# A change to a kernel

A Trainium2 kernel in raw Bass. Each change is traced through the code before it is run; then its result is given, and at the end why.

## The inputs

The reference program's inputs, by name, type and shape:

~~~text
x: float32 [3125, 128]
src: int32 [100000]
dst: int32 [100000]
edge_type_200: int32 [100000]
edge_weight1: float32 [100000, 1]
L0_gnn_V1: float32 [8, 128, 128]
L0_gnn_comp1: float32 [200, 8]
L0_gnn_loop1: float32 [128, 128]
L0_gnn_bias1: float32 [128]
L0_gnn_V2: float32 [8, 128, 128]
L0_gnn_comp2: float32 [200, 8]
L0_gnn_loop2: float32 [128, 128]
L0_gnn_bias2: float32 [128]
L1_gnn_W1: float32 [128, 128]
L1_gnn_b1: float32 [128]
L1_gnn_W2: float32 [128, 128]
L1_gnn_b2: float32 [128]
~~~

## The kernel

This version passes the check below. Parts that the changes do not touch are left out, as marked.

~~~python
from contextlib import ExitStack
import concourse.bass as bass
import numpy as np
from concourse import mybir
ALU = mybir.AluOpType
ACT = mybir.ActivationFunctionType
AX = mybir.AxisListType
F32, F16, BF16, I32, U8 = mybir.dt.float32, mybir.dt.float16, mybir.dt.bfloat16, mybir.dt.int32, mybir.dt.uint8
P = 128
N, D, E, R, NB = 3125, 128, 100000, 200, 8
GROUPS = -(-N // P)
LAST_ROWS = N - (GROUPS - 1) * P
TILES = 784
# ... lines 14 to 24 left out
UNIT_AT.update({at: QUADS + 5 + i for i, at in enumerate(((22, 1), (22, 2), (22, 3), (23, 0), (23, 1), (23, 2), (23, 3), (24, 0), (24, 1)))})
# ... lines 26 to 31 left out
SLOTS_RING = 8
RING = SLOTS_RING * CHUNK
CHUNKS = TILES // CHUNK
CPG = 4
# ... lines 36 to 40 left out
MARGIN = CN + 2
# ... lines 42 to 51 left out
PICKED = 22 * CPG
# ... lines 53 to 56 left out
ET = 8
ET_CHUNKS = TILES // ET
# ... lines 59 to 70 left out
class Chain:
    def __init__(self, eng, sem, base=0):
        self.eng, self.sem, self.at, self.count = eng, sem, base, 0
    def link(self, ins):
        self.at, self.count = self.at + 1, self.count + 1
        ins.then_inc(self.sem, 1)
        self.eng.wait_ge(self.sem, self.at)
# ... lines 78 to 371 left out
class Coefficients:
    def __init__(self, nc, io, t, ctx, name):
# ... lines 374 to 380 left out
        self.onehot_ready, self.product_done, self.coef_ready = sem("onehot_ready"), sem("product_done"), sem("coef_ready")
# ... lines 382 to 387 left out
    def make_onehot(self, eng, m, quarter_m, s):
        after(eng, self.product_done, m - 1)
# ... lines 390 to 394 left out
    def multiply(self, eng, m, s):
# ... lines 396 to 401 left out
        ins.then_inc(self.product_done, 1)
    def scale(self, eng, m, slot=None):
        eng.wait_ge(self.product_done, m + 1)
# ... lines 405 to 438 left out
    def hold(self, act, sem, value):
        if isinstance(value, int) and value <= 0:
            return
        act.wait_ge(sem, value)
        act.sem_inc(self.sem_passed, 1)
# ... lines 444 to 498 left out
        out = t.S[0][:, bass.ds(g, 1), :, :].rearrange("p a b c -> p (a b) c")
        s.activation(out, self.parts[:, :, :], ACT.Copy).then_inc(self.parts_kept, 1)
        if rows_dram is not None:
            self.hold(act, self.parts_kept, 2 * (g + 1))
            act.dma_start(rows_dram[bass.ds(g * P, P), :], one(t.HP[0], g)).then_inc(self.rows_out, 16)
    def dve_x(self, dve, g):
        t, v = self.t, self.nc.vector
        self.k = Chain(dve, self.chain, 8 * g)
        after(dve, self.xs_kept, g)
        dve.wait_ge(self.out_done, g + 1)
        v.tensor_tensor(self.xs[:, :], self.bank(g)[:, 0:P], one(t.X, g), ALU.add).then_inc(self.xs_ready, 1)
        dve.wait_ge(self.xs_ready, g + 1)
        self.k.link(v.bn_stats(self.stats[:, :], self.xs[:, :]))
        dve.sem_inc(self.sem_passed, 1)
        self.k.link(v.bn_aggr(self.mv[:, :], self.stats[:, :]))
        v.tensor_scalar(self.roots[:, 0:1], self.mv[:, 1:2], EPS, None, ALU.add)
        v.tensor_scalar(self.roots[:, 1:2], t.deg[:, bass.ds(g, 1)], 1.0, None, ALU.add).then_inc(self.var_ready, 1)
    def dve_norm(self, dve, g):
        t, v, k = self.t, self.nc.vector, self.k
        dve.wait_ge(self.sd_ready, g + 1)
        k.link(v.reciprocal(self.roots[:, :], self.roots[:, :]))
        v.tensor_scalar(t.dinv[:, bass.ds(g, 1)], self.roots[:, 1:2], 1.0, None, ALU.mult)
        k.link(v.tensor_scalar(self.r[:, :], self.xs[:, :], self.mv[:, 0:1], self.roots[:, 0:1], ALU.subtract, ALU.mult))
        v.tensor_scalar(self.hn[:, :], self.r[:, :], 0.0, None, ALU.max).then_inc(self.hn_ready, 1)
    def dve_parts(self, dve, g):
        t, v, k = self.t, self.nc.vector, Chain(dve, self.chain, 8 * g + 4)
        after(dve, self.parts_kept, g if self.in_chunks else 2 * g)
        dve.wait_ge(self.w1_done, g + 1)
        k.link(v.tensor_scalar(self.hp[:, :], self.bank(g)[:, P:2 * P], self.roots[:, 1:2], None, ALU.mult))
        split(v, k, self.hp, self.r, self.parts, self.parts_ready)
        assert self.k.count == 4 and k.count == 4
def split(v, k, whole, r, parts, done):
    k.link(v.tensor_scalar(parts[:, 0, :], whole[:, :], 1.0, None, ALU.mult))
    k.link(v.tensor_tensor(r[:, :], whole[:, :], parts[:, 0, :], ALU.subtract))
    k.link(v.tensor_scalar(parts[:, 1, :], r[:, :], 1.0, None, ALU.mult))
    v.tensor_tensor(parts[:, 2, :], r[:, :], parts[:, 1, :], ALU.subtract).then_inc(done, 1)
def relational_layer(nc, io, t, layer, rows_in, rows_out):
    name = f"rel{layer}"
    with ExitStack() as ctx:
        sb = lambda n, s, d: ctx.enter_context(nc.sbuf_tensor(f"{name}_{n}", s, d))
        sem = lambda n: semaphore(nc, t, ctx, f"{name}_{n}")
        ps = lambda n: ctx.enter_context(nc.psum_tensor(f"{name}_{n}", [P, 512], F32))
        idx = [sb(f"idx{i}", [P, n * CHUNK], I32) for i, n in enumerate((2, 2, 4))]
        C = [sb(f"C{i}", [P, CHUNK, NB, TW], F32) for i in range(2)]
        ZT = [sb(f"ZT{i}", [P, NB, ZW], F32) for i in range(2)]
        fin = Finish(nc, t, ctx, name, layer, whole=False)
        ps_z = [ps("ps_z0"), ps("ps_z1")]
        idx_ready = sem("idx_ready")
        ring_even, ring_odd = t.first_in if layer == 0 else (sem("ring_even"), sem("ring_odd"))
        consts_ready, match_ready, c_ready = sem("consts_ready"), sem("match_ready"), sem("c_ready")
        z_done, edges_done, zt_kept = sem("z_done"), sem("edges_done"), sem("zt_kept")
        passed = sem("waits_passed")
        ring = t.ring
        keys, nodes, lows = t.ps_c[:, 0:KEYS], t.ps_c[:, 0:TW], t.ps_c[:, 0:P]
        match = [t.ps_c[:, 256 + i * CHUNK * TW:256 + (i + 1) * CHUNK * TW].rearrange("p (i w) -> p i w", w=TW) for i in range(2)]
        node_ids = t.ps_c[:, 384:384 + SRC_BLOCKS]
        if layer == 0:
            M = [sb(f"M{i}", [P, CHUNK, KEYS], BF16) for i in range(2)]
            lo = [sb(f"lo{i}", [P, CHUNK, P], BF16) for i in range(2)]
            A = [sb(f"A{i}", [P, SRC_BLOCKS, ZW], F16) for i in range(2)]
            ps_a = [ps("ps_a0"), ps("ps_a1")]
            m_ready, m_free, a_done, a_kept = sem("m_ready"), sem("m_free"), sem("a_done"), sem("a_kept")
            deg_done, deg_kept, a_out = sem("deg_done"), sem("deg_kept"), sem("a_out")
            deg_sum, deg_summed = sb("deg_sum", [P, P], F32), sem("deg_summed")
            co = Coefficients(nc, io, t, ctx, name)
            sources, ps_p = 2, [ps("ps_p")]
        else:
            ps_early = t.carried[1]
            early_in, row_in = [sem(f"early_in{s}") for s in range(2)], sem("root_row_in")
            early_done, early_kept = sem("early_done"), sem("early_kept")
            root_row = sb("root_row", [P, QUAD * P], F32)
            roots, roots_t = t.norm[:, 5 * P:5 * P + GROUPS], t.norm[0:GROUPS, 0:P]
            plus_ready, root_ready, roots_turned, roots_kept, roots_out = (sem(n) for n in ("plus_ready", "root_ready", "roots_turned", "roots_kept", "roots_out"))
            sources, ps_p = SOURCES, [ps("ps_p0"), t.carried[0]]
            fin.ps_last = ps_p[PICKED % 2]
        src_row, pick = [sb(f"src_row{i}", [P, P], I32) for i in range(sources)], sb("pick", [P, SRC_BLOCKS, P], BF16)
        h_parts = sb("h_parts", [P, SRC_BLOCKS, 3, P], BF16)
        h_rest = t.dst[:, 0:SPLIT_GROUPS * P].rearrange("p (g n) -> p g n", n=P)
        src_in = [sem(f"src_row_in{i}") for i in range(sources)]
        split_chain, split_done = sem("split_chain"), sem("split_done")
# ... lines 579 to 584 stand in the diff
            eng.wait_ge(s, value)
            eng.sem_inc(passed, 1)
        def groups(eng, body):
            for g in range(4):
                body(g, g % 2)
            ends = (FIRST_EARLY, STATIC) if layer else (GROUPS - 3,)
            for begin, end in zip((4,) + ends, ends):
                loop[0] = begin
                with eng.Fori(begin // 2, end // 2) as pair:
                    for parity in range(2):
                        body(pair * 2 + parity, parity)
            for g in range(ends[-1], GROUPS):
                body(g, g % 2)
        def chunks_of(g):
            return CHUNKS - (GROUPS - 1) * CPG if is_group(g, GROUPS - 1) else CPG
        def makes(g, j):
            return layer == 0 and not (isinstance(g, int) and g * CPG + j + AHEAD >= ET_CHUNKS)
        loop = [0]
        def unit_of(g, j):
            if layer == 0:
                return None
            if isinstance(g, int):
                return UNIT_AT.get((g, j))
            return g - FIRST_EARLY if loop[0] == FIRST_EARLY and j == 2 else None
        def blocks_of(u):
            first = u // QUADS * PASS if isinstance(u, int) else 0
            return first, first + PASS
        def bank(b, n):
            return b[:, 0:n * CN].rearrange("p (a n) -> p a n", n=CN)
        def half_bank(b):
            return b[:, 0:SRC_BLOCKS * HN].rearrange("p (a n) -> p a n", n=HN)
        def first_picks(c):
            return isinstance(c, int) and FIRST_PICK <= c < END_PICK and c % 2 == 1
        def number(g, j):
            return 2 * g - 2 + j // 2
        def gathers(s, late=False):
            return CHUNK if late else CHUNK - (1 if layer == 1 else s % 2)
        def landings(half, s, late=False):
            if layer == 1 and late:
                return PICKED // 2 * (gathers(s) * 16) + (half - PICKED // 2) * (CHUNK * 16)
            if layer == 0 and s % 2 == 1:
                return half * (CHUNK * 16) if isinstance(half, int) and half < 3 else half * (gathers(s) * 16) + 2 * 16
            return half * (gathers(s) * 16)
        @block.gpsimd
        def _(pool):
            g_ = nc.gpsimd
            def stage(which, c):
# ... lines 632 to 644 stand in the diff
                    hold(pool, idx_ready, m * 3 + (s // 2 - 2))
                if not is_end and s in (0, 2, 6):
                    stage({0: 1, 2: 2, 6: 0}[s], c + 2)
                which, start = (s // 2, s % 2) if s < 4 else (2, s - 4)
                for i in range(gathers(s, late)):
                    if isinstance(c, int) and c * CHUNK + i >= GATHERED:
                        break
                    if i == HALF:
                        half_way(c)
                    n = start * CHUNK + i
                    g_.indirect_dma_start(ring[:, s * CHUNK + i, :], None, rows_in,
                                          bass.IndirectOffsetOnAxis(ap=idx[which][:, n:n + 1], axis=0)).then_inc(landed, 16)
            def ahead_of(c, h):
                if layer == 0:
                    begun = {(5, 0): 1, (5, 1): 3, (6, 0): 5, (6, 1): 6, (7, 0): 7, (7, 1): 8}
                    hold(pool, co.product_done, begun.get((c, h), 0))
                elif c == 3:
                    hold(pool, split_done, 4 + h)
                elif c >= 4 and h == 1:
                    hold(pool, picked, 2 * c - 4)
                elif c >= 4:
                    hold(pool, picked if c == 4 else edges_done, 2 if c == 4 else c - 4)
            for c in range(FIRST_TILES // CHUNK if layer == 0 else 0, SLOTS_RING):
                landed = (ring_even, ring_odd)[c % 2]
                hold(pool, landed, landings(c // 2, c))
                if c == SLOTS_RING - 2:
                    stage(0, SLOTS_RING)
                for i in range(c * CHUNK, c * CHUNK + gathers(c)):
                    if i % HALF == 0:
                        ahead_of(c, i // HALF % 2)
                    g_.indirect_dma_start(ring[:, i, :], None, rows_in, bass.IndirectOffsetOnAxis(ap=t.idx[:, i:i + 1], axis=0))\
                      .then_inc(landed, 16)
            rounds = CHUNKS // SLOTS_RING
            with pool.Fori(1, PICKED // SLOTS_RING if layer else rounds) as m:
                for s in range(SLOTS_RING):
                    chunk(m, s)
            if layer == 1:
                for s in range(SLOTS_RING):
                    chunk(PICKED // SLOTS_RING, s, late=True)
            for s in range(CHUNKS % SLOTS_RING):
                chunk(rounds, s, is_end=True, late=layer == 1)
        if layer == 0:
            @block.sync
            def _(sp):
                for m in range(AHEAD):
                    co.load(sp, m, m % 4)
                def load_sources(g, j):
                    k, s = number(g + 1, j), j // 2
                    after(sp, pick_ready, 2 * k - 2)
                    rows = io["src"].rearrange("(a n) -> a n", a=1)
                    sp.dma_start(src_row[s][:, :], rows[:, bass.ds((g * CPG + (CPG + j)) * (CHUNK * P) + (CHUNK - 1) * P, P)].to_broadcast([P, P]))\
                      .then_inc(src_in[s], 16)
                def store_slab(q, parity):
                    sp.dma_start(t.A_dram[bass.ds(q, 1), :, :].rearrange("a p (b n) -> (a p) b n", n=P),
                                 A[parity][:, :, MARGIN:MARGIN + P]).then_inc(a_out, 16)
                def group(g, parity):
                    for j in range(chunks_of(g)):
                        if makes(g, j):
                            co.load(sp, g * CPG + (j + AHEAD), (j + AHEAD) % 4)
                        if j % 2 == 1 and not (isinstance(g, int) and not first_picks((g + 1) * CPG + j)):
                            load_sources(g, j)
                        if j == 1 and not is_group(g, 0):
                            sp.wait_ge(a_kept, (g * CPG + 1) * 2)
                            store_slab(g - 1, 1 - parity)
                groups(sp, group)
                sp.wait_ge(a_kept, HALVES)
                store_slab(GROUPS - 1, (GROUPS - 1) % 2)
                sp.wait_ge(a_out, 16 * GROUPS)
        else:
            @block.sync
            def _(sp):
                def load_sources(k, s):
                    after(sp, pick_ready, 2 * (k - (SOURCES - 1)))
                    rows = io["src"].rearrange("(a n) -> a n", a=1)
                    sp.dma_start(src_row[s][:, :], rows[:, bass.ds(k * (CHUNK * P) + (CHUNK - 1) * P, P)].to_broadcast([P, P]))\
                      .then_inc(src_in[s], 16)
                def load_early(u, s):
                    b0, b1 = blocks_of(u)
                    q = u % QUADS if isinstance(u, int) else u
                    n = quad_slabs(q)
# ... lines 725 to 731 left out
                def group(g, parity):
                    for j in range(chunks_of(g)):
                        c = g * CPG + j
                        if not (isinstance(c, int) and c + (SOURCES - 1) >= PICKED):
# ... lines 736 to 754 left out
        def _(dve):
            v = nc.vector
            if layer == 0:
# ... lines 758 to 760 left out
                for m in range(AHEAD):
                    co.make_onehot(dve, m, m // 4, m % 4)
                    if m:
                        co.scale(dve, m - 1, m - 1)
# ... lines 765 to 777 left out
            def weigh(c, s, slot=0):
                after(dve, edges_done, c - 1)
                if layer == 0:
                    dve.wait_ge(co.coef_ready, c + 1)
# ... lines 782 to 795 left out
            def make_pick(c, s, turn, halves=(0, 1)):
                for h in halves:
# ... lines 798 to 800 left out
                    after(dve, picked, 2 * c + (h - 1))
# ... lines 802 to 804 left out
            def keep_picked(c, s, slot):
                dve.wait_ge(picked, 2 * c + 2)
# ... lines 807 to 836 left out
            def group(g, parity):
                is_first, is_last = is_group(g, 0), is_group(g, GROUPS - 1)
                for j in range(chunks_of(g) if layer == 0 or not is_last else 0):
                    c, s = g * CPG + j, j % 2
                    if makes(g, j):
                        co.make_onehot(dve, c + AHEAD, g + (j + AHEAD) // 4, (j + AHEAD) % 4)
                    if layer == 0:
# ... lines 844 to 849 left out
                        if j % 2 == 0:
                            behind = (g, 1) if j == 2 else (g - 1, 3)
                            if not (isinstance(g, int) and not first_picks(c - 1)):
                                keep_picked(number(*behind), 0, (parity * CPG + j - 1) % SLOTS_RING * CHUNK + CHUNK - 1)
# ... lines 854 to 863 left out
                    picks_on = layer == 1 and not (isinstance(c, int) and c + 2 >= PICKED)
                    if picks_on:
                        make_pick(c + 2, (j + 2) % SOURCES, g + (j + 2) // SOURCES, (0,))
                    if layer == 1 and not (isinstance(c, int) and c + 1 >= PICKED):
                        keep_picked(c + 1, 1 - s, (parity * CPG + j + 1) % SLOTS_RING * CHUNK + CHUNK - 1)
# ... lines 869 to 873 left out
                    if layer == 0 and not (isinstance(c, int) and c + AHEAD - 1 >= ET_CHUNKS):
                        co.scale(dve, c + (AHEAD - 1), (parity * CPG + j + AHEAD - 1) % COEF_RING)
# ... lines 876 to 903 left out
        def _(pe):
# ... lines 905 to 908 left out
            if layer == 0:
                for m in range(AHEAD):
                    co.multiply(pe, m, m % 2)
# ... lines 912 to 930 left out
            def sum_slab(c, s, at):
                keyed = lambda s, i: M[s][:, i, :].rearrange("p (a w) -> p a w", w=TW)
                half_at = (at[0:HALF], at[PE_ROW:PE_ROW + HALF])
                for h in range(2):
# ... lines 935 to 937 left out
                    if h == 0:
                        if not (isinstance(c, int) and c == 0):
                            ins = m_.matmul(into[:, :, 0:1], lo[1 - s][:, CHUNK - 1, :], keyed(1 - s, CHUNK - 1)[:, :, bass.ds(at[CHUNK + 1], 1)],
# ... lines 941 to 943 left out
                    else:
                        m_.matmul(into[:, :, 0:1], lo[s][:, HALF - 1, :], keyed(s, HALF - 1)[:, :, bass.ds(at[PE_ROW + HALF], 1)],
# ... lines 946 to 950 left out
            def sum_edges(g, c, j, at):
# ... lines 952 to 955 left out
                late = layer == 1 and isinstance(c, int) and c >= PICKED
# ... lines 957 to 976 left out
            def pick_rows(c, s):
                after(pe, row_ready, c - 1)
                for h, (b0, n) in enumerate(PICK_HALVES):
# ... lines 980 to 983 left out
                    ins.then_inc(picked, 1)
            def pick_sixth(c, k, which):
# ... lines 986 to 994 left out
                if which == 2:
                    ins.then_inc(picked, 1)
# ... lines 997 to 1004 left out
            def group(g, parity):
                is_first, is_last = is_group(g, 0), is_group(g, GROUPS - 1)
                for j in range(chunks_of(g) if layer == 0 or not is_last else 0):
# ... lines 1008 to 1017 left out
                    at = [pe.snap(r, min_val=0, max_val=limit) for r, limit in zip(regs + half_regs, limits)]
# ... lines 1019 to 1022 left out
                    if layer == 0:
                        sum_slab(c, j % 2, at)
# ... lines 1025 to 1030 left out
                    if makes(g, j):
                        co.multiply(pe, c + AHEAD, j % 2)
                    if picks_here:
                        pick_sixth(nth, j, 1)
                    if layer == 1 and not (isinstance(c, int) and c + 1 >= PICKED):
# ... lines 1036 to 1038 left out
                    s, n = sum_edges(g, c, j, at)
                    first = (parity * CPG + j) * CHUNK
                    for i in range(n):
                        if layer == 1 and i == CHUNK - 1 and not (isinstance(c, int) and c >= PICKED):
# ... lines 1043 to 1047 left out
                        ins = m_.matmul(bank(ps_z[s], NB)[:, :, bass.ds(at[i], TW)], ring[:, first + i, :], C[s][:, i, :, :],
                                        start=False, stop=(i == n - 1))
                    ins.then_inc(z_done, 1)
                    if not (isinstance(c, int) and c == CHUNKS - 1):
                        next_bank(c, s)
                        m_.matmul(bank(ps_z[1 - s], NB)[:, :, 0:1], ring[:, first + CHUNK - 1, :], C[s][:, CHUNK - 1, :, bass.ds(at[CHUNK], 1)],
                                  start=False, stop=False).then_inc(edges_done, 1)
# ... lines 1055 to 1069 left out
            if layer == 1:
                q, parity = GROUPS - 1, (GROUPS - 1) % 2
                places = [[pe.snap(r, min_val=0, max_val=MAX_AT if i < CHUNK else TW - 1) for i, r in enumerate(end)] for end in ends]
                def last_edges(j):
# ... lines 1074 to 1079 left out
                    if j == 0:
                        next_bank(c, s)
                        m_.matmul(bank(ps_z[1 - s], NB)[:, :, 0:1], ring[:, first + CHUNK - 1, :], C[s][:, CHUNK - 1, :, bass.ds(places[j][CHUNK], 1)],
                                  start=False, stop=False).then_inc(edges_done, 1)
# ... lines 1084 to 1109 left out
        def _(act):
# ... lines 1111 to 1113 left out
            def places(g, j, parity, at):
                copies = [(parity, at[0])]
                if j == 0 and not is_group(g, 0):
                    copies.append((1 - parity, at[1]))
                if j == CPG - 1 and not is_group(g, GROUPS - 1):
                    copies.append((1 - parity, at[1]))
                return copies
            def spread_slab(g, j, parity, at, h):
# ... lines 1122 to 1126 left out
                for into, column in places(g, j, parity, at):
                    ins = s_.activation(A[into][:, :, bass.ds(column, HN)], half_bank(ps_a[h]), ACT.Copy)
                ins.then_inc(a_kept, 1)
            def spread(g, j, parity, at, s):
# ... lines 1131 to 1134 left out
                for into, column in places(g, j, parity, at):
# ... lines 1136 to 1149 left out
            def group(g, parity):
                is_first, is_last = is_group(g, 0), is_group(g, GROUPS - 1)
                for j in range(chunks_of(g)):
# ... lines 1153 to 1156 left out
                    at = [act.snap(r, min_val=0, max_val=MARGIN + P) for r in regs + half_regs]
                    if layer == 0:
                        spread_slab(g, j, parity, at[2:4], 0)
                        spread_slab(g, j, parity, at[4:6], 1)
                    if layer == 1 and j == 0 and not (isinstance(g, int) and g < 2):
                        fin.act_hnT(act, g - 2)
                    spread(g, j, parity, at, s)
# ... lines 1164 to 1378 left out
    def hold(self, act, sem, value):
        if isinstance(value, int) and value <= 0:
            return
        act.wait_ge(sem, value)
        act.sem_inc(self.passed, 1)
# ... lines 1384 to 1388 left out
        hold = lambda sem, value: self.hold(act, sem, value)
# ... lines 1390 to 1423 left out
def any_order_coefficients(nc, io, t):
    with ExitStack() as ctx:
        co = Coefficients(nc, io, t, ctx, "any_coef")
        block = ctx.enter_context(nc.Block())
        def chunks(eng, step):
            for m in range(4):
                step(m, 0, m)
            with eng.Fori(1, ET_CHUNKS // 4) as four:
                for s in range(4):
                    step(four * 4 + s, four, s)
            for m in range(ET_CHUNKS // 4 * 4, ET_CHUNKS):
                step(m, m // 4, m % 4)
        @block.sync
        def _(sp):
            chunks(sp, lambda m, quarter_m, s: co.load(sp, m, s))
        @block.tensor
        def _(pe):
            chunks(pe, lambda m, quarter_m, s: co.multiply(pe, m, s % 2))
        @block.vector
        def _(dve):
            def step(m, quarter_m, s):
                co.make_onehot(dve, m, quarter_m, s)
                co.scale(dve, m)
# ... lines 1447 to 1707 left out
def kernel(**inputs):
# ... lines 1709 to 1714 left out
    for name in _INS:
        a = _np.ascontiguousarray(inputs[name])
        arrays[f"in_{name}_dram"] = a
        io[name] = nc.dram_tensor(f"in_{name}_dram", a.shape, _mybir.dt.from_np(a.dtype), kind="ExternalInput").ap()
# ... lines 1719 to 1722 left out
~~~

## The check

Each version is built for the chip and then run in the instruction-level simulator with its race detector on. The run must end, and the outputs must be finite and agree with the reference within bounds. A version can fail by a data race, a semaphore race, a deadlock, NaN or inf, wrong values, a read of memory that it has not written, or a refusal by the build. The simulator fills memory that was never written with NaN and refuses most reads of bytes that still belong to an earlier tile.

## Change 1, to the kernel above

~~~diff
--- before.py
+++ after.py
@@ -579,6 +579,7 @@
         pick_ready, picked, row_ready = sem("pick_ready"), sem("picked"), sem("row_ready")
         block = ctx.enter_context(nc.Block())
         AHEAD = 6
+        LEAD = 4
         def hold(eng, s, value):
             if isinstance(value, int) and value <= 0:
                 return
@@ -632,13 +633,14 @@
                 n = (2, 2, 4)[which] * CHUNK
                 g_.tensor_copy(idx[which][:, :], t.idx[:, bass.ds(c * CHUNK, n)]).then_inc(idx_ready, 1)
             def half_way(c):
+                at = c - LEAD
                 if layer == 0:
-                    hold(pool, co.product_done, c)
+                    hold(pool, co.product_done, at + (AHEAD + 1) if not (isinstance(c, int) and at + (AHEAD + 1) > ET_CHUNKS) else ET_CHUNKS)
                 else:
-                    hold(pool, picked, 2 * c - 10 if not (isinstance(c, int) and 2 * c - 10 > 2 * PICKED) else 2 * PICKED)
+                    hold(pool, picked, 2 * at + 4 if not (isinstance(c, int) and at + 2 > PICKED) else 2 * PICKED)
             def chunk(m, s, is_end=False, late=False):
                 c = m * SLOTS_RING + s
-                hold(pool, edges_done, c - (SLOTS_RING - 1))
+                hold(pool, edges_done, c - LEAD)
                 landed = (ring_even, ring_odd)[s % 2]
                 hold(pool, landed, landings(m * (SLOTS_RING // 2) + s // 2, s, late))
                 if s in (0, 2, 4):
~~~

### Trace

1. Hunks in order.
 - Hunk 1 adds the constant `LEAD = 4` beside `AHEAD = 6`, for both layers.
 - Hunk 2, `half_way`: adds `at = c - LEAD`. Layer 0's threshold on `product_done` goes from `c` to `c + 3`, capped at `ET_CHUNKS`. Layer 1's threshold on `picked` goes from `2c - 10` to `2c - 4`, capped at `2 * PICKED`.
 - Hunk 2, `chunk`: the `edges_done` threshold goes from `c - 7` to `c - 4`. No buffer, bank, shape or index changes; only Pool's waits before gathers into `ring` do.

2. Constants. N=3125 gives GROUPS=25. TILES=784 and ET=8 give ET_CHUNKS=98. `coef_ready >= c + 1` and `makes` pair coefficient chunk and ring chunk one to one, so CHUNK is 8 and CHUNKS is 98. The last group has 98-96=2 chunks. PICKED is 88. `rounds` is 12, with a tail of 2.

3. Is a ring slot still free when overwritten? Chunk c takes the slot of c-8. PE increments `edges_done` once per chunk after its ring matmuls, so the old `c - 7` meant chunks 0..c-8 were finished. The new `c - 4` means 0..c-5 are finished. At c=8, Pool waits for 4, where 1 was enough. The new value implies the old one on every trip, so the overwrite is still covered. The late chunks of layer 1 also gather the last tile, which DVE's `keep_picked` filled for c-8; PE read it before the same increment.

4. Can the stronger `edges_done` wait close a cycle? At c=8, PE must finish chunk 3, gathered before the dynamic loop. At c=50, chunk 45 must finish, and its gathers precede chunk 50 in Pool's order. At c=97, the value is 93, so chunk 92 must finish. Increments stop at 97 (chunks 0..96), because layer 0 excludes `c == CHUNKS - 1` and layer 1's `last_edges` increments only for `j == 0`. The value 93 is reachable.

5. Half-way wait, layer 0. PE first runs six multiplies, then at step p runs `co.multiply(pe, p + AHEAD, ...)` before `sum_edges` and before the ring matmuls of p. Hence `product_done` reaches p+7 inside step p. For c, the value c+3 is reached in step c-4. At c=8 it is 11, multiply 10, PE step 4, needing finished ring chunks only up to 3. At c=50 it is 53, in step 46. Neither needs the second half of chunk c.

6. Upper end in layer 0: a dynamic c is never capped, so does it ask for more than 98? The loop ends at m=11, s=7, c=95, value exactly 98. Multiply 97 runs in step 91, where `makes` sees 91+6=97 < 98. The tail values 99 and 100 are both capped to 98. No value is out of reach.

7. Does DVE need Pool's later chunks to feed those multiplies? `make_onehot` waits for `product_done >= m - 1`; for m=c+2 that is c+1, from PE step c-6. `keep_picked` in layer 0 fills the tile of the preceding chunk, with sources loaded by SP. `weigh` waits on `edges_done >= c - 1` of its own chunk and on coefficients. None of these printed waits names a gather four or more chunks ahead.

8. Half-way wait, layer 1. DVE's step p keeps the picks of p+1 and waits for `picked >= 2(p+1) + 2 = 2p + 4`. With p = c-4 that is exactly 2c-4. PE's matching branch `c + 1 >= PICKED` stands before `sum_edges`; its body is left out. At c=8 the value is 12, picks through chunk 5. At c=87, the last dynamic trip, it is 170, below 176. For c=88, 89, 90 it is 172, 174, 176; from 91 the condition `at + 2 > PICKED` caps it at 176. The final pick belongs to PE step 86, and c=90 has already waited for chunk 85, so the step is reachable.

9. Prologue handover. Layer 1's `ahead_of` already uses `edges_done >= c - 4` and `picked >= 2c - 4` for c=5..7, so c=8 continues it. Layer 0's last value is 8 at (7, 1), reached in PE step 1 on chunk 0's rows.

10. Did the old waits order the `idx` rewrites or the landing counts? At s=6 `idx[0]` is rewritten. The even landing wait there covers s=0, and the odd one at s=5 covers s=1. Both `hold(pool, landed, ...)` lines are untouched. Each `hold` still adds one to `passed`, except for integers at or below zero; the changed values are all positive, so the count of increments is unchanged.

11. Expressions: `c - LEAD` and `2 * at + 4` are the affine kind used before; with m from 1 the smallest value is 4. `LEAD` is defined before the closures run.

12. Weighing: every wait is stronger and reachable, so the only real danger is deadlock. The riskiest is layer 0's uncapped c=95 wait for 98, closed by `co.multiply(pe, c + AHEAD, j % 2)` in step 91 ahead of that step's ring matmuls. PE's landing waits are in omitted lines. The forecast is a pass.

Verdict before the run: it passes the check (chance of passing: 94 in 100).

### Result

The version passed the check. It also gave the right result on a Trainium2 chip.

## Why change 1 passed

A near version deadlocked:

~~~text
DeadlockException: Deadlock detected!
simulate(): machine quiescent with 8 timeline(s) still parked — deadlock:
  The program has branches, so an instruction said to be still to come may never run.
  Core 0: PL is stuck at I-978 (EventSemaphore, just before kernel.py:657): rel0_product_done (Sem175) is 98 and must be >= 99. Everything found on this core that adds to it has run; PE I-7406 (Matmult, kernel.py:400) is the last in program order.
  Core 0: DVE is stuck at I-2357 (TensorReduce, kernel.py:809): rel0_picked (Sem182) is 91 and must be >= 92. PE I-8043 (Matmult, kernel.py:995) would add 1, but comes 12 instructions after I-8027, where PE is stuck.
[cut]
~~~

From that version to this one:

~~~diff
--- before.py
+++ after.py
@@ -580,5 +580,5 @@
         block = ctx.enter_context(nc.Block())
         AHEAD = 6
-        LEAD = 3
+        LEAD = 4
         def hold(eng, s, value):
             if isinstance(value, int) and value <= 0:
~~~

The place most likely to break is the uncapped end of layer 0's loop. `half_way` waits for `product_done` of `at + (AHEAD + 1)`, which is c + 3 with `LEAD = 4`. The cap at `ET_CHUNKS` applies only where `isinstance(c, int)` holds, so no trip of `pool.Fori` gets it. The last such trip has m = 11, s = 7, c = 95 and asks for 98. There are exactly 98 multiplies, 0 to 97. Multiply 97 is issued in PE step 91, before that step's ring matmuls, so it does not need chunk 95. The unrolled c = 96 and 97 would ask for 99 and 100 but are capped.

With `LEAD = 3` the formula gives c + 4, so c = 95 asks for 99. The message says this: `rel0_product_done (Sem175) is 98 and must be >= 99`, with everything found that adds to it already run. DVE's missing pick sits behind a stuck PE, likely waiting for rows Pool never gathered.

The `edges_done` wait, c - 4, is stronger than c - 7 and so keeps the ring slot's reader finished. At c = 97 it asks for 93 of 97 increments. The rule, that a wait may not exceed the total of its increments, comes from the code's counts and the message. The chip run also gave the right result.

The trace in hindsight. Step 6 decided it: it noticed that a dynamic c is not capped and computed 98 at c = 95 against 98 multiplies, the very margin the near version overruns by one. Steps 4, 5 and 8 recount correctly, including 170 at c = 87 and 176 at c = 90.

Step 12 is false in "every wait is stronger": in layer 1 the half-way wait is 176 before and after for c = 93 to 97, so the waits there are equal. None is weaker, and the conclusion stands. Step 3 is too broad where it says that `keep_picked` filled the last tile of c-8 for the late chunks: that holds for c = 88 to 95, but at c = 96 the chunk before in that slot is 88, itself late, whose last tile Pool gathered. PE's increment covers that reader as well.

Step 7 speaks only of printed waits, and steps 8 and 12 name PE lines left out; the pass settles those doubts for the simulator, and the chip's right result agrees.

To carry over. When a lookahead constant raises a semaphore threshold, compute it at the last trip of the dynamic loop against the total of increments, and check whether a cap guarded by `isinstance(c, int)` applies there at all.
